# A change to a kernel

A Trainium2 kernel in Tile for eight cores. Each change is traced through the code before it is run; then its result is given, and at the end why.

## The inputs

From the reference program:

~~~python
kernel_name = 'mk_adaln_d1_jaxref_r8_71baa8'
_drawn_inputs = setup_float32
def setup_float32(seed: int=0):
    np.random.seed(seed)
    _w = jnp.asarray
    def _L0_attn_setup():
        import jax, jax.numpy as jnp
        import numpy as np
        HIDDEN = 256
        KEY = 256
        EPS = 1e-05
        key = jax.random.key(0)
        k1, k2, k3 = jax.random.split(key, 3)
        B, S = (4, 256)
        x = jax.random.normal(k1, (B, S, HIDDEN), dtype=jnp.float32)
        bq = 1.0 / np.sqrt(HIDDEN)
        qkv = jax.random.uniform(k2, (HIDDEN, KEY * 3), minval=-bq, maxval=bq, dtype=jnp.float32)
        bo = 1.0 / np.sqrt(KEY)
        o_proj = jax.random.uniform(k3, (KEY, HIDDEN), minval=-bo, maxval=bo, dtype=jnp.float32)
        gamma = jnp.ones((HIDDEN,), dtype=jnp.float32)
        beta = jnp.zeros((HIDDEN,), dtype=jnp.float32)
        return {'x': x, 'qkv': qkv, 'o_proj': o_proj, 'gamma': gamma, 'beta': beta}
    _L0_attn_in = _L0_attn_setup()
    def _L0_ffn_setup():
        import jax, jax.numpy as jnp
        import numpy as np
        TOP_K = 4
        key = jax.random.key(0)
        ks = jax.random.split(key, 8)
        B, S, D, E, H, HS = (2, 256, 256, 16, 128, 512)
        scaled = lambda k, shape, fan: jax.random.normal(k, shape, jnp.float32) * fan ** (-0.5)
        return {'x': jax.random.normal(ks[0], (B, S, D), jnp.float32), 'w_router': scaled(ks[1], (D, E), D), 'we1': scaled(ks[2], (E, D, H), D), 'we3': scaled(ks[3], (E, D, H), D), 'we2': scaled(ks[4], (E, H, D), H), 'ws1': scaled(ks[5], (D, HS), D), 'ws3': scaled(ks[6], (D, HS), D), 'ws2': scaled(ks[7], (HS, D), HS)}
    _L0_ffn_in = _L0_ffn_setup()
    _L0_c = _w((lambda *s: np.random.randn(*s).astype(np.float32) * 0.05)(2, 256))
    _L0_wmod = _w((lambda *s: np.random.randn(*s).astype(np.float32) * 0.05)(256, 6 * 256) * 256 ** (-0.5))
    _d = {'L0_attn_x': _L0_attn_in['x'], 'L0_attn_qkv': _L0_attn_in['qkv'], 'L0_attn_o_proj': _L0_attn_in['o_proj'], 'L0_attn_gamma': _L0_attn_in['gamma'], 'L0_attn_beta': _L0_attn_in['beta'], 'L0_ffn_w_router': _L0_ffn_in['w_router'], 'L0_ffn_we1': _L0_ffn_in['we1'], 'L0_ffn_we3': _L0_ffn_in['we3'], 'L0_ffn_we2': _L0_ffn_in['we2'], 'L0_ffn_ws1': _L0_ffn_in['ws1'], 'L0_ffn_ws3': _L0_ffn_in['ws3'], 'L0_ffn_ws2': _L0_ffn_in['ws2'], 'L0_c': _L0_c, 'L0_wmod': _L0_wmod}
    _x0 = _d['L0_attn_x']
    _d['L0_attn_x'] = jax.random.normal(jax.random.fold_in(jax.random.key(0), 1), (2, 1024, 256), dtype=_x0.dtype)
    del _x0
    return _d
def setup_float32(seed=0):
    import zlib
    import numpy as np
    out = dict(_drawn_inputs(seed))
    spreads = {'L0_attn_gamma': (1.0, 0.6), 'L0_attn_beta': (0.0, 0.8)}
    factors = {'L0_attn_qkv': 5.127,
     'L0_attn_o_proj': 5.288,
     'L0_ffn_w_router': 3.585,
     'L0_ffn_we1': 3.366,
     'L0_ffn_we3': 3.273,
     'L0_ffn_we2': 3.227,
     'L0_ffn_ws1': 7.321,
     'L0_ffn_ws3': 6.899,
     'L0_ffn_ws2': 6.845}
    for name, (base, spread) in spreads.items():
        noise = np.random.default_rng([zlib.crc32(name.encode()), seed]).standard_normal(out[name].shape)
        drawn = base * np.exp(spread * noise) if base else spread * noise
        out[name] = jnp.asarray(drawn.astype(out[name].dtype))
    for name, factor in factors.items():
        out[name] = (out[name] * factor).astype(out[name].dtype)
    return out
def setup_inputs():
    return {k: jnp.asarray(v).astype(jnp.bfloat16) for k, v in setup_float32(0).items()}
~~~

## The kernel

This version passes the check below.

~~~python
import ml_dtypes
import numpy as np
import concourse.bass as bass
from concourse import mybir
from concourse.libnrt import PhysicalAddress, get_dma_mask_from_physical, logical_to_physical_core_id
BF = mybir.dt.bfloat16
F16 = mybir.dt.float16
F32 = mybir.dt.float32
I32 = mybir.dt.int32
AF = mybir.ActivationFunctionType
ALU = mybir.AluOpType
AX = mybir.AxisListType
ENG = mybir.EngineType
NEG = -1e30
EPS = 1e-5
NARM = 512
def input_shard_spec():
    return {"L0_attn_x": ("core_a", None, None), "L0_c": ("core_a", None)}
def mask_table():
    t = np.zeros((4, 128, 512), np.float32)
    p = np.arange(128)
    for j in range(4):
        for m in range(4):
            ok = (j ^ m) <= j
            bad = (p[None, :] > p[:, None]) | ((p[None, :] == p[:, None]) & (not ok))
            t[j, :, 128 * m : 128 * m + 128] = np.where(bad, NEG, 0.0)
    return t.astype(ml_dtypes.bfloat16)
def phys_of(arm, rank):
    lg = arm.logical - arm.logical % 8 + rank
    return logical_to_physical_core_id(lg, arm.node_id_4, trn_type="TRN2")
def engines(src, dsts, n):
    free = 0xFFFF
    for d in dsts:
        free &= get_dma_mask_from_physical(src, d)
    mine = [e for e in range(16) if free >> e & 1][:n]
    assert len(mine) == n
    return sum(1 << e for e in mine)
class InOrder:
    def __init__(self, eng, link):
        self.eng, self.link, self.prev, self.on = eng, link, None, True
    def __getattr__(self, name):
        op = getattr(self.eng, name)
        def call(*args, **kw):
            inst = op(*args, **kw)
            if self.on:
                if self.prev is not None:
                    self.link(inst, self.prev, "written order")
                self.prev = inst
            return inst
        return call
def kernel(tc, ins, outs):
    nc = tc.nc
    out = outs[0]
    x = ins["L0_attn_x"]
    g, sy = nc.gpsimd, nc.sync
    mask_d = nc.inline_tensor(mask_table(), name="mask_tab")
    cw_d = [nc.dram_tensor(f"cw_dram{k}", [16, 128], BF) for k in range(2)]
    def dep(inst, on, cls, why):
        tc.add_manual_dep(inst.ins, on.ins.name, mybir.DependencyInfo(cls, mybir.DependencyReason.DATA), reason=why)
    def after(inst, on, why):
        dep(inst, on, mybir.DependencyClass.Sync, why)
    def behind(inst, on, why):
        dep(inst, on, mybir.DependencyClass.NoSync, why)
    v, s, t = InOrder(nc.vector, behind), InOrder(nc.scalar, behind), InOrder(nc.tensor, behind)
    p = InOrder(nc.gpsimd, behind)
    with (
        tc.sbuf_pool(name="sb", bufs=1) as sb,
        tc.sbuf_pool(name="wk", bufs=4) as wk,
        tc.psum_pool(name="ps", bufs=1) as pp,
    ):
        T = lambda shape, dt, name: sb.tile(shape, dt, name=name)
        B = lambda name, bank: pp.tile([128, 512], F32, name=name, tag=f"b{bank}", bufs=1)
        H = lambda name, bank, dt=F16: pp.tile([128, 1024], dt, name=name, tag=f"b{bank}", bufs=1)
        cT = T([128, 2], BF, "cT")
        s.dma_start(out=cT[:], in_=ins["L0_c"][0].rearrange("(k c) -> k c", c=2))
        xq = T([128, 2, 256], BF, "xq")
        xv = x[0].rearrange("(k p j) d -> j p k d", p=128, j=4)
        for arm in tc.SwitchCoreId([ENG.SP], n=128):
            sy.dma_start(out=xq[:], in_=xv[arm.logical % 4])
        s.preload_act_table_set("natural_log_exp_and_others")
        wmod = T([128, 2, 1536], BF, "wmod")
        wmv = ins["L0_wmod"].rearrange("(k c) n -> k c n", c=2)
        g.dma_start(out=wmod[:, :, 256:512], in_=wmv[:, :, 256:512])
        ident = T([128, 128], BF, "ident")
        qkv = T([128, 2, 768], BF, "qkv")
        qkv_v = ins["L0_attn_qkv"].rearrange("(c k) n -> k c n", c=2)
        sy.dma_start(out=wmod[:, :, 0:256], in_=wmv[:, :, 0:256])
        sy.dma_start(out=qkv[:, :, 0:512], in_=qkv_v[:, :, 0:512])
        gb_ = T([128, 2, 2], BF, "gb_")
        sy.dma_start(out=gb_[:, 0], in_=ins["L0_attn_gamma"].rearrange("(c k) -> k c", c=2))
        sy.dma_start(out=gb_[:, 1], in_=ins["L0_attn_beta"].rearrange("(c k) -> k c", c=2))
        sy.dma_start(out=qkv[:, :, 512:768], in_=qkv_v[:, :, 512:768])
        wo = T([128, 2, 256], BF, "wo")
        sy.dma_start(out=wo[:], in_=ins["L0_attn_o_proj"].rearrange("(c k) n -> k c n", c=2))
        sy.dma_start(out=wmod[:, :, 768:1536], in_=wmv[:, :, 768:1536])
        wr = T([128, 2, 16], BF, "wr")
        ws1 = T([128, 2, 512], BF, "ws1")
        ws3 = T([128, 2, 512], BF, "ws3")
        ws2 = T([128, 4, 256], BF, "ws2")
        w1 = T([128, 16, 2, 128], BF, "w1")
        w3 = T([128, 16, 2, 128], BF, "w3")
        w2 = T([128, 16, 256], BF, "w2")
        sy.dma_start(out=wr[:], in_=ins["L0_ffn_w_router"].rearrange("(k c) n -> k c n", c=2))
        frac = T([128, 128], BF, "frac")
        ones = T([128, 512], BF, "ones")
        v.memset(frac[:], 1.0 / 128.0)
        v.memset(ones[:], 1.0)
        fin = [T([128, 8, 256], BF, f"fin{k}") for k in range(2)]
        v.memset(fin[0][:, 1:8], 0.0)
        v.memset(fin[1][:, 1:3], 0.0)
        zT = T([128, 4, 2, 2, 128], F16, "zT")
        zn = T([128, 4, 2, 256], F16, "zn")
        eps = T([128, 1], F32, "eps")
        one = T([128, 1], F32, "one")
        lg = T([128, 2, 28], F32, "lg")
        half = T([128, 1], F32, "half")
        one16 = T([128, 128], F16, "one16")
        id16 = T([128, 128], F16, "id16")
        gbf = T([128, 2, 2], F32, "gbf")
        gk = T([128, 2], F32, "gk")
        wo16 = T([128, 2, 256], F16, "wo16")
        masks = T([128, 512], BF, "masks")
        g.affine_select(
            out=ident[:], in_=ones[:, 0:128], pattern=[[1, 128]], compare_op=ALU.is_equal, fill=0.0, base=0, channel_multiplier=-1,
        )
        g.memset(eps[:], EPS)
        g.memset(one[:], 1.0)
        g.memset(half[:], -0.5)
        pid = g.partition_id()
        got = g.dma_start(out=masks[:], in_=mask_d[bass.ds(pid % 4, 1)].rearrange("o p k -> (o p) k"))
        behind(g.memset(fin[1][:, 3:8], 0.0), got, "the masks are asked for first")
        def warm(n, bank=7):
            wp = B("wp", bank)
            for _ in range(n):
                t.matmul(wp[:], lhsT=frac[:], rhs=ones[:], start=True, stop=True)
        with tc.collective(
            replica_groups=[list(range(8))], shared_outs=[zT[:, 1:4], zn[:, 1:4], fin[0][:, 1:8], fin[1][:, 1:8]], sems=6
        ) as cc:
            zsem, fsem = cc.sems[0:4], cc.sems[4:6]
            e1 = T([128, 2], F32, "e1")
            scT = T([128, 2], BF, "scT")
            st = T([128, 2, 6], F32, "st")
            mv = T([128, 2, 2], F32, "mv")
            rs = T([128, 2], F32, "rs")
            xm = T([128, 2, 256], F16, "xm")
            h = T([128, 2, 256], F16, "h")
            st2 = T([128, 2, 6], F32, "st2")
            mv2 = T([128, 2, 2], F32, "mv2")
            rs2 = T([128, 2], F32, "rs2")
            wT = T([128, 3, 2, 256], F16, "wT")
            mm = T([128, 2, 256], F16, "mm")
            bqv = T([128, 4], F16, "bqv")
            qb = T([128, 2], F32, "qb")
            vo = T([128, 2, 256], F16, "vo")
            bvo = T([128, 256], F32, "bvo")
            base = T([128, 2, 256], F32, "base")
            gab = T([128, 256], F32, "gab")
            gs = T([128, 256], F32, "gs")
            ga = T([128, 256], F32, "ga")
            sbc = T([128, 2, 2], F32, "sbc")
            gcol = T([128, 2, 2], F32, "gcol")
            gcs = T([128, 2, 2], F32, "gcs")
            diag = T([128, 4, 128], F16, "diag")
            rows = T([128, 2, 256], F32, "rows")
            gbm, rgb = rows[:, 0], rows[:, 1]
            def rstd(dst, var):
                s.activation(dst, var, AF.Ln, bias=eps[:])
                s.activation(dst, dst, AF.Exp, scale=-0.5)
            def modrow(ps, off, first=True):
                for c in range(2):
                    t.matmul(
                        ps[:, 0:256], lhsT=scT[:, c : c + 1].to_broadcast([128, 128]), rhs=wmod[:, c, off : off + 256],
                        start=first and c == 0, stop=c == 1,
                    )
            s.activation(e1[:], cT[:], AF.Exp, scale=-1.0)
            s.dma_start(out=wmod[:, :, 512:768], in_=wmv[:, :, 512:768])
            v.tensor_scalar(e1[:], e1[:], 1.0, None, op0=ALU.add)
            v.reciprocal(e1[:], e1[:])
            v.tensor_tensor(scT[:], e1[:], cT[:], op=ALU.mult)
            def w_transpose(w, bank):
                tp = H("wtp", bank, BF)
                tv = tp[:, 0:512].rearrange("p (b d) -> p b d", b=2)
                for b in range(2):
                    for c in range(2):
                        t.transpose(
                            tv[:, b, 128 * c : 128 * c + 128],
                            qkv[:, c, 256 * w + 128 * b : 256 * w + 128 * b + 128], ident[:],
                        )
                if w < 2:
                    return lambda: s.activation(wT[:, w], tv, AF.Copy)
                return (
                    lambda e: e.tensor_copy(wT[:, w, 0], tv[:, 0]),
                    lambda e: e.activation(wT[:, w, 1], tv[:, 1], AF.Copy),
                )
            c1, sa = B("c1", 0), B("sa", 1)
            t.matmul(c1[:, 0:256], lhsT=frac[:], rhs=ones[:, 0:256], start=True, stop=False)
            warm(4)
            modrow(c1, 256, first=False)
            modrow(sa, 0)
            wt0 = w_transpose(0, 2)
            wt1 = w_transpose(1, 3)
            for k in range(2):
                v.bn_stats(st[:, k], xq[:, k])
            for k in range(2):
                v.bn_aggr(mv[:, k], st[:, k])
            rstd(rs[:], mv[:, :, 1])
            p.tensor_copy(id16[:], ident[:])
            p.memset(one16[:], 1.0)
            p.memset(lg[:], NEG)
            p.tensor_copy(gbf[:], gb_[:])
            p.tensor_scalar(gk[:], gbf[:, 0], 1.0 / 16.0, None, op0=ALU.mult)
            for k in range(2):
                v.scalar_tensor_tensor(xm[:, k], xq[:, k], mv[:, k, 0:1], c1[:, 0:256], op0=ALU.subtract, op1=ALU.mult)
            def modulated(k):
                v.scalar_tensor_tensor(h[:, k], xm[:, k], rs[:, k : k + 1], sa[:, 0:256], op0=ALU.mult, op1=ALU.add)
            def normal(k):
                v.tensor_scalar(zn[:, 0, k], h[:, k], mv2[:, k, 0:1], rs2[:, k : k + 1], op0=ALU.subtract, op1=ALU.mult)
            def z_transpose(k):
                ztp = H("ztp", k)
                for c in range(2):
                    t.transpose(ztp[:, 128 * c : 128 * c + 128], zn[:, 0, k, 128 * c : 128 * c + 128], id16[:])
                return v.tensor_copy(zT[:, 0, k], ztp[:, 0:256].rearrange("p (c i) -> p c i", c=2))
            modulated(0)
            v.bn_stats(st2[:, 0], h[:, 0])
            v.bn_aggr(mv2[:, 0], st2[:, 0])
            wt0()
            wt1()
            p.tensor_copy(wo16[:], wo[:])
            small = B("small", 6)
            bps, psb = small[:, 0:4], small[:, 6:12]
            for i in range(2):
                for b in range(2):
                    for c in range(2):
                        t.matmul(
                            bps[:, 2 * i + b : 2 * i + b + 1],
                            lhsT=qkv[:, c, 512 * i + 128 * b : 512 * i + 128 * b + 128], rhs=gb_[:, 1, c : c + 1],
                            start=c == 0, stop=c == 1,
                        )
            wt2 = w_transpose(2, 4)
            s.activation(bqv[:], bps, AF.Copy)
            rstd(rs2[:, 0:1], mv2[:, 0, 1:2])
            modulated(1)
            v.bn_stats(st2[:, 1], h[:, 1])
            normal(0)
            mps = []
            for c in range(2):
                mp = B("mp", 2 + c)
                for b in range(2):
                    t.matmul(mp[:, 0:256], lhsT=wT[:, 0, b, 128 * c : 128 * c + 128], rhs=wT[:, 1, b], start=b == 0, stop=b == 1)
                mps.append(mp)
            qbp = mps[1][:, 256:258]
            for c in range(2):
                for b in range(2):
                    t.matmul(
                        qbp[:, c : c + 1], lhsT=wT[:, 1, b, 128 * c : 128 * c + 128], rhs=bqv[:, b : b + 1],
                        start=b == 0, stop=b == 1,
                    )
            psg = B("psg", 7)
            modrow(psg, 512)
            v.bn_aggr(mv2[:, 1], st2[:, 1])
            wt2[0](v)
            s.activation(mm[:, 0], mps[0][:, 0:256], AF.Copy, scale=gbf[:, 0, 0:1])
            rstd(rs2[:, 1:2], mv2[:, 1, 1:2])
            s.activation(mm[:, 1], mps[1][:, 0:256], AF.Copy, scale=gbf[:, 0, 1:2])
            evacs = [z_transpose(0)]
            normal(1)
            v.tensor_scalar(gs[:], psg[:, 0:256], 0.0, 0.5, op0=ALU.is_ge, op1=ALU.subtract)
            sps = [B("sp0", 5), B("sp1", 1), B("sp2", 0)]
            t.matmul(sps[0][:], lhsT=ident[:], rhs=masks[:], start=True, stop=False)
            for i, off in enumerate((768, 1024, 1280)):
                for c_ in range(2):
                    for c in range(2):
                        cols = slice(off + 128 * c_, off + 128 * c_ + 128) if i == 2 else slice(off + c_, off + 256, 2)
                        t.matmul(
                            psb[:, 2 * i + c_ : 2 * i + c_ + 1], lhsT=wmod[:, c, cols], rhs=scT[:, c : c + 1],
                            start=c == 0, stop=c == 1,
                        )
            t.matmul(sps[2][:], lhsT=ident[:], rhs=masks[:], start=True, stop=False)
            qT = T([128, 2, 256], F16, "qT")
            def q_rows(k):
                ks = slice(128 * k, 128 * k + 128)
                qps = []
                for c in range(2):
                    qp = B("qp", ((2, 3), (4, 7))[k][c])
                    for d in range(2):
                        t.matmul(qp[:, 0:128], lhsT=mm[:, d, 128 * c : 128 * c + 128], rhs=zT[:, 0, k, d], start=d == 0, stop=d == 1)
                    qps.append(qp)
                s.activation(qT[:, 0, ks], qps[0][:, 0:128], AF.Identity, bias=qb[:, 0:1], scale=gk[:, 0:1])
                return lambda: v.tensor_scalar(qT[:, 1, ks], qps[1][:, 0:128], gk[:, 1:2], qb[:, 1:2], op0=ALU.mult, op1=ALU.add)
            def own_scores(idx, qt, kh):
                for c in range(2):
                    t.matmul(
                        sps[idx][:, 0:128], lhsT=qT[:, c, 128 * qt : 128 * qt + 128], rhs=zT[:, 0, kh, c],
                        start=qt != kh and c == 0, stop=False,
                    )
            v.tensor_tensor(qb[:], qbp, gk[:], op=ALU.mult)
            evacs.append(z_transpose(1))
            wt2[1](s)
            s.activation(gab[:], psg[:, 0:256], AF.Abs, scale=2.0)
            s.activation(gcs[:, 0], psb[:, 4:6], AF.Abs, scale=1.6)
            v.tensor_scalar(gcs[:, 1], psb[:, 4:6], 0.0, 0.5, op0=ALU.is_ge, op1=ALU.subtract)
            q_rows(0)()
            q_rows(1)()
            own_scores(0, 0, 0)
            v.scalar_tensor_tensor(gcol[:, 0], gcs[:, 0], 0.4, gcs[:, 1], op0=ALU.max, op1=ALU.mult)
            v.scalar_tensor_tensor(ga[:], gab[:], 0.5, gs[:], op0=ALU.max, op1=ALU.mult)
            def residual(k):
                p.tensor_tensor(base[:, k], h[:, k], ga[:], op=ALU.mult)
                p.tensor_tensor(base[:, k], base[:, k], xq[:, k], op=ALU.add)
            parts = [(2 * i + k, buf, k) for i, buf in enumerate((zT, zn)) for k in range(2)]
            for arm in tc.SwitchCoreId([ENG.Pool], n=NARM):
                r = arm.logical % 8
                me = arm.pa.phys
                to = [phys_of(arm, r ^ m) for m in range(1, 4)]
                for i, buf, k in parts:
                    dsts = []
                    for m in range(1, 4):
                        pa = PhysicalAddress.from_phys(to[m - 1])
                        dsts.append(bass.Dst(buf[:, m, k], rid=pa.rid, pnc=pa.pnc, write_sem=zsem[i].sem))
                    cc.remote_dma_fused(
                        [bass.RemoteDMATransfer(dma_engine_mask=engines(me, to, 16), srcs=[buf[:, 0, k]], dsts=dsts)]
                    )
            for i, buf, k in parts:
                cc.wait_inc(zsem[i], 48, acquire=[buf[:, 1:4, k]])
            nmx = T([128, 4], F32, "nmx")
            sm = T([128, 3], F32, "sm")
            rsum = T([128, 2], F32, "rsum")
            pn = T([128, 3, 4, 128], F16, "pn")
            pT = T([128, 3, 4, 128], F16, "pT")
            x1 = T([128, 2, 256], F32, "x1")
            x1g = T([128, 2, 256], F16, "x1g")
            st3 = T([128, 2, 6], F32, "st3")
            mv3 = T([128, 2, 2], F32, "mv3")
            rs3 = T([128, 2], F32, "rs3")
            oT = T([128, 2, 2, 128], F16, "oT")
            xh = T([128, 2, 2, 128], F16, "xh")
            h2 = T([128, 2, 2, 128], BF, "h2")
            ss = T([128, 1], F32, "ss")
            def scores(idx, qt, kh):
                for c in range(2):
                    t.matmul(
                        sps[idx][:, 128:512].rearrange("p (m i) -> p m i", m=3), lhsT=qT[:, c, 128 * qt : 128 * qt + 128],
                        rhs=zT[:, 1:4, kh, c], start=False, stop=c == 1,
                    )
            def row_max(idx):
                return v.reduce_max(nmx[:, idx : idx + 1], sps[idx][:], axis=AX.X, negate=True)
            def exps(idx, bias):
                s.activation(pn[:, idx].rearrange("p m i -> p (m i)"), sps[idx][:], AF.Exp, bias=bias, accum_out=sm[:, idx : idx + 1])
            def p_tr(idx, bank):
                tp = H("ptp", bank)
                for m in range(4):
                    t.transpose(tp[:, 128 * m : 128 * m + 128], pn[:, idx, m], id16[:])
                flat = pT[:, idx].rearrange("p m i -> p (m i)")
                return lambda e=v: v.tensor_copy(flat, tp[:, 0:512]) if e is v else e.activation(flat, tp[:, 0:512], AF.Copy)
            def pv(op, parts, first, last):
                n = 8 * len(parts)
                i = 0
                for idx, kh in parts:
                    for c in range(2):
                        for m in range(4):
                            t.matmul(
                                op[:, 128 * c : 128 * c + 128], lhsT=zn[:, m, kh, 128 * c : 128 * c + 128], rhs=pT[:, idx, m],
                                start=first and i == 0, stop=last and i == n - 1,
                            )
                            i += 1
            def o_copy(op, k):
                v.tensor_copy(oT[:, k].rearrange("p c i -> p (c i)"), op[:, 0:256])
            def proj_mm(k, bank):
                pr = B("pr", bank)
                for c in range(2):
                    t.matmul(pr[:, 0:256], lhsT=oT[:, k, c], rhs=vo[:, c], start=c == 0, stop=c == 1)
                return lambda: v.scalar_tensor_tensor(x1[:, k], pr[:, 0:256], rsum[:, k : k + 1], base[:, k], op0=ALU.mult, op1=ALU.add)
            def norm2(k):
                for c in range(2):
                    v.tensor_scalar(
                        xh[:, k, c], x1[:, k, c:256:2], mv3[:, k, 0:1], rs3[:, k : k + 1], op0=ALU.subtract, op1=ALU.mult,
                    )
            def ln2(k):
                hp0 = H("hp0", 0)
                hps = [hp0[:, 0:128], hp0[:, 128:256] if k else H("hp1", 5)[:, 0:128]]
                for c in range(2):
                    t.transpose(hps[c], xh[:, k, c], id16[:])
                for c in range(2):
                    v.tensor_scalar(h2[:, k, c], hps[c], sbc[:, 1, c : c + 1], sbc[:, 0, c : c + 1], op0=ALU.mult, op1=ALU.add)
            residual(0)
            scores(0, 0, 0)
            own_scores(1, 1, 0)
            own_scores(2, 1, 1)
            row_max(0)
            exps(0, nmx[:, 0:1])
            scores(1, 1, 0)
            ahead = row_max(1)
            def weights(o, i):
                after(sy.dma_start(out=o, in_=i), ahead, "weights behind the exchange")
            weights(ws1[:], ins["L0_ffn_ws1"].rearrange("(k c) n -> k c n", c=2))
            weights(ws3[:], ins["L0_ffn_ws3"].rearrange("(k c) n -> k c n", c=2))
            for q in range(2):
                es = slice(8 * q, 8 * q + 8)
                for w, nm in ((w1, "L0_ffn_we1"), (w3, "L0_ffn_we3")):
                    weights(w[:, es], ins[nm][es].rearrange("e (k c) h -> k e c h", c=2))
            weights(ws2[:], ins["L0_ffn_ws2"].rearrange("(n p) d -> p n d", p=128))
            weights(w2[:], ins["L0_ffn_we2"].rearrange("e h d -> h e d"))
            bvp = B("bvp", 2)
            for b in range(2):
                t.matmul(bvp[:, 0:256], lhsT=bqv[:, 2 + b : 3 + b].to_broadcast([128, 128]), rhs=wo16[:, b], start=b == 0, stop=b == 1)
            scores(2, 1, 1)
            s.activation(bvo[:], bvp[:, 0:256], AF.Copy)
            s.activation(sbc[:, 0], psb[:, 0:2], AF.Copy)
            s.activation(sbc[:, 1], psb[:, 2:4], AF.Identity, bias=one[:])
            row_max(2)
            p.tensor_tensor(bvo[:], bvo[:], ga[:], op=ALU.mult)
            p.tensor_tensor(base[:, 0], base[:, 0], bvo[:], op=ALU.add)
            residual(1)
            p.tensor_tensor(base[:, 1], base[:, 1], bvo[:], op=ALU.add)
            vp = B("vp", 4)
            vpv = vp[:].rearrange("p (c e) -> p c e", c=2)
            def values(c):
                for b in range(2):
                    t.matmul(vpv[:, c], lhsT=wT[:, 2, b, 128 * c : 128 * c + 128], rhs=wo16[:, b], start=b == 0, stop=b == 1)
            values(0)
            ptr0 = p_tr(0, 3)
            values(1)
            ptr0()
            v.tensor_tensor(nmx[:, 3:4], nmx[:, 1:2], nmx[:, 2:3], op=ALU.min)
            for c in range(2):
                v.scalar_tensor_tensor(vo[:, c], vpv[:, c], gbf[:, 0, c : c + 1], ga[:], op0=ALU.mult, op1=ALU.mult)
            warm(2)
            op0 = B("op0", 2)
            pv(op0, [(0, 0)], True, True)
            o_copy(op0, 0)
            v.reciprocal(rsum[:, 0:1], sm[:, 0:1])
            v.reciprocal(gcol[:, 1], gcol[:, 0])
            p.tensor_tensor(
                diag[:], id16[:].unsqueeze(1).to_broadcast([128, 4, 128]),
                gcol[:].rearrange("p w c -> p (w c)").unsqueeze(2).to_broadcast([128, 4, 128]), op=ALU.mult,
            )
            exps(1, nmx[:, 3:4])
            exps(2, nmx[:, 3:4])
            p_tr(1, 5)()
            proj_mm(0, 4)()
            tr2 = p_tr(2, 3)
            v.bn_stats(st3[:, 0], x1[:, 0])
            v.bn_aggr(mv3[:, 0], st3[:, 0])
            tr2(s)
            rstd(rs3[:, 0:1], mv3[:, 0, 1:2])
            op1 = B("op1", 1)
            pv(op1, [(1, 0)], True, False)
            pv(op1, [(2, 1)], False, True)
            warm(3)
            norm2(0)
            s.activation(oT[:, 1].rearrange("p c i -> p (c i)"), op1[:, 0:256], AF.Copy)
            ln2(0)
            s.preload_act_table_set("silu_and_others")
            v.tensor_tensor(ss[:], sm[:, 1:2], sm[:, 2:3], op=ALU.add)
            v.reciprocal(rsum[:, 1:2], ss[:])
            proj_1 = proj_mm(1, 4)
            def second_rows():
                v.bn_stats(st3[:, 1], x1[:, 1])
                yield
                v.bn_aggr(mv3[:, 1], st3[:, 1])
                yield
                p.tensor_scalar(rs3[:, 1:2], mv3[:, 1, 1:2], EPS, None, op0=ALU.add)
                p.tensor_tensor(rs3[:, 1:2], rs3[:, 1:2], half[:], op=ALU.pow)
                yield
                yield
                norm2(1)
            lr = T([128, 2, 20], F32, "lr")
            ex = T([128, 2, 24], F32, "ex")
            pick = T([128, 2, 16], F32, "pick")
            en = T([128, 2, 24], F32, "en")
            cs = T([128, 2], F32, "cs")
            cwb = T([128, 2, 16], BF, "cwb")
            cwT = T([16, 2, 128], BF, "cwT")
            cwe = T([128, 2, 16, 128], BF, "cwe")
            gt = T([128, 2, 5, 512], BF, "gt")
            def router(k):
                rp = B("rp", 0)
                for c in range(2):
                    t.matmul(rp[:, 0:16], lhsT=h2[:, k, c], rhs=wr[:, c], start=c == 0, stop=c == 1)
                v.tensor_scalar(lg[:, k, 0:16], rp[:, 0:16], 0.5, None, op0=ALU.mult)
                yield
                v.max(lg[:, k, 20:28], lg[:, k, 0:16])
                yield
                s.activation(ex[:, k], lg[:, k, 0:24], AF.Tanh, bias=lg[:, k, 20:21], scale=-1.0)
                v.memset(lg[:, k, 24:28], NEG)
                yield
                v.match_replace(lr[:, k], lg[:, k, 20:28], lg[:, k, 0:20], 2 * NEG)
                yield
                v.tensor_tensor(pick[:, k], lg[:, k, 0:16], lr[:, k, 0:16], op=ALU.is_gt)
                yield
                v.tensor_scalar(en[:, k], ex[:, k], 1.0, None, op0=ALU.add)
                yield
                v.reciprocal(en[:, k], en[:, k])
                yield
                v.scalar_tensor_tensor(en[:, k], ex[:, k], 1.0, en[:, k], op0=ALU.subtract, op1=ALU.mult)
                yield
                v.reduce_sum(cs[:, k : k + 1], en[:, k, 20:24], axis=AX.X)
                yield
                v.reciprocal(cs[:, k : k + 1], cs[:, k : k + 1])
                yield
                v.scalar_tensor_tensor(cwb[:, k], en[:, k, 0:16], cs[:, k : k + 1], pick[:, k], op0=ALU.mult, op1=ALU.mult)
                yield
            def spread(k):
                ctp = H("ctp", 5, BF)
                t.transpose(ctp[0:16, 0:128], cwb[:, k], ident[:])
                v.tensor_copy(cwT[:, k], ctp[0:16, 0:128])
                sy.dma_start(out=cw_d[k][:, :], in_=cwT[:, k])
                return sy.dma_start(
                    out=cwe[:, k].rearrange("p e i -> p (e i)"),
                    in_=cw_d[k][:, :].rearrange("e i -> (e i)").unsqueeze(0).to_broadcast([128, 2048]),
                )
            def up(k, blk, by_act=False, mid=None):
                pair = ((2, 3), (6, 4), (1, 7))[(5 * k + blk) % 3]
                ap_, bp_ = B("ap_", pair[0]), B("bp_", pair[1])
                for ps, sw, ew in ((ap_, ws1, w1), (bp_, ws3, w3)):
                    if mid and ps is bp_:
                        mid()
                    for o in range(4):
                        e = 4 * (blk - 1) + o
                        for c in range(2):
                            lw = sw[:, c, 128 * o : 128 * o + 128] if blk == 0 else ew[:, e, c]
                            t.matmul(ps[:, 128 * o : 128 * o + 128], lhsT=lw, rhs=h2[:, k, c], start=c == 0, stop=c == 1)
                sl = wk.tile([128, 512], BF, name="sl", tag="sl", bufs=6)
                s.activation(sl[:], ap_[:], AF.Silu)
                share = 1.0 if blk else 0.25
                if by_act:
                    bl = wk.tile([128, 512], BF, name="bl", tag="bl", bufs=6)
                    s.activation(bl[:], bp_[:], AF.Copy, scale=share)
                    return lambda: v.tensor_tensor(gt[:, k, blk], bl[:], sl[:], op=ALU.mult)
                return lambda: v.scalar_tensor_tensor(gt[:, k, blk], bp_[:], share, sl[:], op0=ALU.mult, op1=ALU.mult)
            accs = []
            def weigh(k, blk):
                v.tensor_tensor(
                    gt[:, k, blk], gt[:, k, blk],
                    cwe[:, k, 4 * blk - 4 : 4 * blk].rearrange("p e i -> p (e i)"), op=ALU.mult,
                )
            def down(k, blk):
                if blk == 0:
                    t.matmul(accs[k][:, 0:256], lhsT=id16[:], rhs=x1g[:, k], start=True, stop=False)
                for o in range(4):
                    w = ws2[:, o] if blk == 0 else w2[:, 4 * (blk - 1) + o]
                    t.matmul(accs[k][:, 0:256], lhsT=gt[:, k, blk, 128 * o : 128 * o + 128], rhs=w, start=False, stop=blk == 4 and o == 3)
            def send(k):
                done = v.tensor_tensor(fin[k][:, 0], accs[k][:, 0:256], gbm, op=ALU.mult)
                for arm in tc.SwitchCoreId([ENG.Pool], n=NARM):
                    r = arm.logical % 8
                    me = arm.pa.phys
                    if r:
                        dst = phys_of(arm, 0)
                        pa = PhysicalAddress.from_phys(dst)
                        cc.remote_dma(
                            fin[k][:, r], fin[k][:, 0], remote_sem=fsem[k], pid=pa.pnc, routing_id=pa.rid,
                            dma_engine_mask=engines(me, [dst], 8),
                        )
                    else:
                        cc.wait_inc(fsem[k], 56, acquire=[fin[k][:, 1:8]])
                return done
            ov = out.rearrange("b (k p j) d -> p b k j d", p=128, j=4)
            def store(k, r, n, q):
                b, j = divmod(r, 4)
                return q.dma_start(out=ov[:, b, k, j : j + n], in_=fin[k][:, r : r + n])
            def weave(*chains):
                chains = list(chains)
                while chains:
                    chains = [c for c in chains if next(c, 0) is None]
            cast = []
            first = router(0)
            for _ in range(3):
                next(first)
            proj_1()
            gp = B("gp", 7)
            def gate_rows():
                t.matmul(gp[:], lhsT=one16[:], rhs=diag[:].rearrange("p w i -> p (w i)"), start=True, stop=True)
            prods = [up(0, 0, True, gate_rows)]
            s.activation(rows[:].rearrange("p w d -> p (w d)"), gp[:], AF.Copy)
            weave(second_rows(), first)
            prods.append(up(0, 1, True))
            prods.append(up(0, 2, True))
            ln2(1)
            second = router(1)
            def turn():
                cast.append(spread(0))
            prods.append(up(0, 3, True, turn))
            for _ in range(3):
                next(second)
            weave(second)
            for k in range(2):
                p.tensor_tensor(x1g[:, k], x1[:, k], rgb, op=ALU.mult)
            prods.append(up(0, 4, True))
            lasts = [up(1, 0)]
            prods.pop(0)()
            lasts.append(up(1, 1, False, lambda: cast.append(spread(1))))
            for prod in prods + lasts:
                prod()
            for blk in range(2, 5):
                up(1, blk)()
                if blk > 2:
                    weigh(0, 2 * blk - 5)
                    weigh(0, 2 * blk - 4)
            accs += [B("acc0", 5), B("acc1", 0)]
            down(0, 0)
            down(1, 0)
            for blk in range(1, 5):
                down(0, blk)
                weigh(1, blk)
            send(0)
            for blk in range(1, 5):
                down(1, blk)
            rest = send(1)
            for r, q in ((0, sy), (4, nc.scalar)):
                after(store(0, r, 4, q), rest, "behind the last rows on their way")
            store(1, 0, 1, sy)
            store(1, 1, 3, sy)
            store(1, 4, 4, nc.scalar)
~~~

## The check

Each version is built for the chip and then run in the instruction-level simulator with its race detector on. The run must end, and the outputs must be finite and agree with the reference within bounds. A version can fail by a data race, a semaphore race, a deadlock, NaN or inf, wrong values, a read of memory that it has not written, or a refusal by the build. The simulator fills memory that was never written with NaN and refuses most reads of bytes that still belong to an earlier tile. Tile gives a tile its slot at its first write; tiles of one tag take their slots in the order in which the code first writes them, while other ready work may be reordered; a deadlock over slots is found when the kernel is built.

## Change 1, to the kernel above

~~~diff
--- before.py
+++ after.py
@@ -187,7 +187,7 @@
                             qkv[:, c, 256 * w + 128 * b : 256 * w + 128 * b + 128], ident[:],
                         )
                 if w < 2:
-                    return lambda: s.activation(wT[:, w], tv, AF.Copy)
+                    return lambda e=s: s.activation(wT[:, w], tv, AF.Copy) if e is s else e.tensor_copy(wT[:, w], tv)
                 return (
                     lambda e: e.tensor_copy(wT[:, w, 0], tv[:, 0]),
                     lambda e: e.activation(wT[:, w, 1], tv[:, 1], AF.Copy),
@@ -199,18 +199,18 @@
             modrow(sa, 0)
             wt0 = w_transpose(0, 2)
             wt1 = w_transpose(1, 3)
-            for k in range(2):
-                v.bn_stats(st[:, k], xq[:, k])
-            for k in range(2):
-                v.bn_aggr(mv[:, k], st[:, k])
-            rstd(rs[:], mv[:, :, 1])
+            v.bn_stats(st[:, 0], xq[:, 0])
+            v.bn_stats(st[:, 1], xq[:, 1])
+            v.bn_aggr(mv[:, 0], st[:, 0])
+            rstd(rs[:, 0:1], mv[:, 0, 1:2])
+            v.bn_aggr(mv[:, 1], st[:, 1])
+            rstd(rs[:, 1:2], mv[:, 1, 1:2])
+            for k, e in enumerate((v, p)):
+                e.scalar_tensor_tensor(xm[:, k], xq[:, k], mv[:, k, 0:1], c1[:, 0:256], op0=ALU.subtract, op1=ALU.mult)
             p.tensor_copy(id16[:], ident[:])
-            p.memset(one16[:], 1.0)
-            p.memset(lg[:], NEG)
+            wt1(p)
             p.tensor_copy(gbf[:], gb_[:])
             p.tensor_scalar(gk[:], gbf[:, 0], 1.0 / 16.0, None, op0=ALU.mult)
-            for k in range(2):
-                v.scalar_tensor_tensor(xm[:, k], xq[:, k], mv[:, k, 0:1], c1[:, 0:256], op0=ALU.subtract, op1=ALU.mult)
             def modulated(k):
                 v.scalar_tensor_tensor(h[:, k], xm[:, k], rs[:, k : k + 1], sa[:, 0:256], op0=ALU.mult, op1=ALU.add)
             def normal(k):
@@ -224,8 +224,9 @@
             v.bn_stats(st2[:, 0], h[:, 0])
             v.bn_aggr(mv2[:, 0], st2[:, 0])
             wt0()
-            wt1()
             p.tensor_copy(wo16[:], wo[:])
+            p.memset(one16[:], 1.0)
+            p.memset(lg[:], NEG)
             small = B("small", 6)
             bps, psb = small[:, 0:4], small[:, 6:12]
             for i in range(2):
@@ -237,11 +238,11 @@
                             start=c == 0, stop=c == 1,
                         )
             wt2 = w_transpose(2, 4)
+            rstd(rs2[:, 0:1], mv2[:, 0, 1:2])
             s.activation(bqv[:], bps, AF.Copy)
-            rstd(rs2[:, 0:1], mv2[:, 0, 1:2])
             modulated(1)
+            normal(0)
             v.bn_stats(st2[:, 1], h[:, 1])
-            normal(0)
             mps = []
             for c in range(2):
                 mp = B("mp", 2 + c)
@@ -258,13 +259,14 @@
             psg = B("psg", 7)
             modrow(psg, 512)
             v.bn_aggr(mv2[:, 1], st2[:, 1])
+            evacs = [z_transpose(0)]
+            for c in range(2):
+                s.activation(mm[:, c], mps[c][:, 0:256], AF.Copy, scale=gbf[:, 0, c : c + 1])
+            rstd(rs2[:, 1:2], mv2[:, 1, 1:2])
             wt2[0](v)
-            s.activation(mm[:, 0], mps[0][:, 0:256], AF.Copy, scale=gbf[:, 0, 0:1])
-            rstd(rs2[:, 1:2], mv2[:, 1, 1:2])
-            s.activation(mm[:, 1], mps[1][:, 0:256], AF.Copy, scale=gbf[:, 0, 1:2])
-            evacs = [z_transpose(0)]
+            v.tensor_scalar(gs[:], psg[:, 0:256], 0.0, 0.5, op0=ALU.is_ge, op1=ALU.subtract)
             normal(1)
-            v.tensor_scalar(gs[:], psg[:, 0:256], 0.0, 0.5, op0=ALU.is_ge, op1=ALU.subtract)
+            v.tensor_tensor(qb[:], qbp, gk[:], op=ALU.mult)
             sps = [B("sp0", 5), B("sp1", 1), B("sp2", 0)]
             t.matmul(sps[0][:], lhsT=ident[:], rhs=masks[:], start=True, stop=False)
             for i, off in enumerate((768, 1024, 1280)):
@@ -293,13 +295,12 @@
                         sps[idx][:, 0:128], lhsT=qT[:, c, 128 * qt : 128 * qt + 128], rhs=zT[:, 0, kh, c],
                         start=qt != kh and c == 0, stop=False,
                     )
-            v.tensor_tensor(qb[:], qbp, gk[:], op=ALU.mult)
+            q_rows(0)()
             evacs.append(z_transpose(1))
             wt2[1](s)
             s.activation(gab[:], psg[:, 0:256], AF.Abs, scale=2.0)
             s.activation(gcs[:, 0], psb[:, 4:6], AF.Abs, scale=1.6)
             v.tensor_scalar(gcs[:, 1], psb[:, 4:6], 0.0, 0.5, op0=ALU.is_ge, op1=ALU.subtract)
-            q_rows(0)()
             q_rows(1)()
             own_scores(0, 0, 0)
             v.scalar_tensor_tensor(gcol[:, 0], gcs[:, 0], 0.4, gcs[:, 1], op0=ALU.max, op1=ALU.mult)
~~~

### Trace

1. The diff, hunk by hunk.
 - `w_transpose`: for `w < 2` the returned lambda takes `e=s`. With `s` it issues the old ScalarE copy, with anything else `e.tensor_copy(wT[:, w], tv)`. Here `tv` is a view of `tp = H("wtp", bank, BF)`, tag b2 or b3.
 - First statistics: `rstd(rs[:], ...)` becomes two column calls. `xm[:, 0]` stays on `v` and `xm[:, 1]` goes to `p`, both reading `c1` (tag b0). `wt1(p)` is added, and the memsets of `one16` and `lg` leave this place.
 - After `wt0()`: the old `wt1()` goes and the two memsets come in.
 - `rstd(rs2[:, 0:1], ...)` goes ahead of `bqv`, and `normal(0)` ahead of `bn_stats(st2[:, 1], ...)`.
 - `z_transpose(0)` (b0) goes ahead of the `mm` copies. `wt2[0](v)` (b4), `gs` (b7) and `qb` (b3) are reordered on `v`.
 - `q_rows(0)()` (b2, b3) goes ahead of `z_transpose(1)` (b1).

2. The lambda's binding. Does `s.activation(...) if e is s else e.tensor_copy(...)` select properly? `wt0()` leaves `e=s`, so the ScalarE branch runs. `wt1(p)` passes `p = InOrder(nc.gpsimd, behind)`, which is not `s`, so `p.tensor_copy(wT[:, 1], tv)` is issued. The name `p` is bound at kernel scope before use. The shapes agree: `wT[:, 1]` is [128, 2, 256] and `tv` is [128, 2, 256] after `rearrange("p (b d) -> p b d", b=2)`. The binding closes; the operands remain to be tested.

3. Split statistics. Does every reader of `mv` and `rs` still have its bytes?
 - `bn_stats` fills `st[:, 0]` and `st[:, 1]`. `bn_aggr(mv[:, 0], ...)` precedes `rstd(rs[:, 0:1], mv[:, 0, 1:2])`, and the same pair follows for column 1.
 - `rstd` is an Ln with `bias=eps[:]` followed by an Exp, both on one column of shape [128, 1]. `eps` is set by `g.memset(eps[:], EPS)`.
 - `modulated(0)` reads `rs[:, 0:1]` and `modulated(1)` reads `rs[:, 1:2]`.
 All bytes are written first, so this closes.

4. The engine of `xm`. The line is `for k, e in enumerate((v, p))`.
 - Trip k=0: `v.scalar_tensor_tensor(xm[:, 0], xq[:, 0], mv[:, 0, 0:1], c1[:, 0:256], ...)`. VectorE takes one PSUM tensor, `c1`, and one SBUF tensor, `xq`, which is legal.
 - Trip k=1, the last: `p.scalar_tensor_tensor(xm[:, 1], xq[:, 1], mv[:, 1, 0:1], c1[:, 0:256], ...)`.
 Where does `c1` live? `c1, sa = B("c1", 0), B("sa", 1)`, and `B` is `pp.tile([128, 512], F32, ...)` with `pp` from `tc.psum_pool(name="ps", bufs=1)`. It is in PSUM, since matmuls write it. Can GpSimd read it? The Trainium skill, on the PSUM page, says that GpSimd has no PSUM port at all, and that a GpSimd instruction with a PSUM operand fails the compiler back end's verifier. No SBUF copy of `c1` is made under that name. This suspicion does not close: the operand is illegal.

5. `wt1(p)`. Is `tv` in SBUF, perhaps? `H = lambda name, bank, dt=F16: pp.tile([128, 1024], dt, ...)` uses the same PSUM pool, and `t.transpose(tv[...], ...)` writes it, as TensorE can write only PSUM. So `p.tensor_copy(wT[:, 1], tv)` is a second GpSimd read of PSUM. The engine is named explicitly through `nc.gpsimd`, not chosen by `nc.any`, so nothing can reroute it. The rule of step 4 applies to it as well.

6. The other `p` work in these hunks.
 - `id16` reads `ident`, `gbf` reads `gb_`, `gk` reads `gbf` and `wo16` reads `wo`: all SBUF.
 - The memsets of `one16` and `lg` write SBUF. The first reader of `one16` is `gate_rows`, far later. `lg` is first overwritten by `router(0)`, and `v` is made to wait on the tile dependency.
 These are legal.

7. `rs2` and `normal(0)`. `bn_aggr(mv2[:, 0], ...)` precedes `rstd(rs2[:, 0:1], ...)`, and `normal(0)` reads `h[:, 0]`, `mv2[:, 0, 0:1]` and `rs2[:, 0:1]`. Moving `bqv` one place later on `s` puts it still ahead of the `qbp` matmuls that read `bqv[:, b : b + 1]`. This closes.

8. Slots, taking the placements as if the operands were legal.
 - b0: `c1` is finished by the two `xm` readers. `z_transpose(0)` allocates its `ztp` next, and `sps[2]` is first written by `t.matmul(sps[2][:], lhsT=ident[:], ...)` after that. On `t` the transposes wait for `normal(0)`, which is ahead of them on `v` and needs nothing later from `t`.
 - b4: `wt2` is first written at `w_transpose(2, 4)`. Its readers are `wt2[0](v)` and `wt2[1](s)`, both ahead of the `q_rows(1)` evacuations.
 - b1: `sa` is read by `modulated(0)` and `modulated(1)`. `z_transpose(1)` comes next, and `sps[1]` is first written by `own_scores(1, 1, 0)`.
 No slot cycle appears.

9. `q_rows(0)` ahead of `z_transpose(1)`. Its `qp` tiles take b2 and b3 after `mps[0]` and `mps[1]`. The readers of those are the two `mm` copies on `s` and `v.tensor_tensor(qb[:], qbp, gk[:], op=ALU.mult)`, now issued ahead of it. It reads `zT[:, 0, 0]`, evacuated by `z_transpose(0)`, as well as `gk` and `qb`. On `v`, `normal(1)` is ahead of `qb` and waits for `rs2[:, 1:2]`. The `s` order is `mm` 0, `mm` 1, `rstd`, so `s` reaches it without needing a later `v` result. No cycle and no unwritten read: this closes.

10. The exchange. `zT[:, 0, k]` and `zn[:, 0, k]` are still written before the sends in program order. The loop over `parts` and `wait_inc(zsem[i], 48, ...)` are untouched, so three senders times 16 still give 48. This closes.

11. Weighing. Ordering, slots, initialisation and counts all hold in the changed regions. Two instructions do not: `scalar_tensor_tensor` on `p` reading `c1`, and `tensor_copy` on `p` reading the `wtp` tile. Both name GpSimd explicitly with a PSUM input, on every arm and every schedule, and an operand rule is met while the kernel is built, before any simulated value or race. The first in written order is the `xm[:, 1]` line, and `wt1(p)` is independently enough. The forecast is a refusal by the build.

Verdict before the run: the build refuses it (chance of passing: 2 in 100).

### Result

The version was refused by the build.

~~~text
ValueError: I-349: Engine Pool is invalid for TensorScalarPtr instruction. Must be DVE. A scalar_tensor_tensor runs only on the Vector engine (DVE), and the compiler refuses the program. Use nc.vector.scalar_tensor_tensor
~~~

## Trying a fix

I-349 says that Pool is invalid for TensorScalarPtr, the instruction of a `scalar_tensor_tensor`, which only the Vector engine runs. The only such call on Pool is trip k=1 of `for k, e in enumerate((v, p)):`, where `e` is `p`. Step 4 singled out that call, but for its PSUM operand `c1`; the reported rule is on the opcode, so an SBUF copy of `c1` would not satisfy it. The PSUM fault of step 5 stands as well: `wt1(p)` makes Pool read the `wtp` tile. A repair that keeps the `scalar_tensor_tensor` calls needs VectorE for both `xm` columns, and an engine with a PSUM port for `wt1`. `wt1(v)` uses the new `e` branch and keeps that copy off ScalarE, which restoring `wt1()` would not. The split statistics, the moved memsets and the new orders can stay.

~~~diff
--- before.py
+++ after.py
@@ -206,8 +206,8 @@
             v.bn_aggr(mv[:, 1], st[:, 1])
             rstd(rs[:, 1:2], mv[:, 1, 1:2])
-            for k, e in enumerate((v, p)):
-                e.scalar_tensor_tensor(xm[:, k], xq[:, k], mv[:, k, 0:1], c1[:, 0:256], op0=ALU.subtract, op1=ALU.mult)
+            for k in range(2):
+                v.scalar_tensor_tensor(xm[:, k], xq[:, k], mv[:, k, 0:1], c1[:, 0:256], op0=ALU.subtract, op1=ALU.mult)
             p.tensor_copy(id16[:], ident[:])
-            wt1(p)
+            wt1(v)
             p.tensor_copy(gbf[:], gb_[:])
             p.tensor_scalar(gk[:], gbf[:, 0], 1.0 / 16.0, None, op0=ALU.mult)
~~~

No Pool instruction then has the refused opcode or a PSUM input. The risk is the longer `v` chain: `wt1(v)` stands ahead of `modulated(0)` and waits for the b3 transposes. Those need only `qkv`, `ident` and earlier TensorE work, whose `scT` is written before on `v`, so no cycle forms. Bank b3 is still read out before `mps[1]` takes it. No count or space total changes. A fault hidden in the other reorderings is the remaining, small risk. Chance of passing: 91 in 100.

The patched version passed the check.

The pass confirms that the build accepts both `xm` calls and `wt1` on `v`, and that the kept reorderings run with them; no run tested a hunk alone, and the patched version was not run on a chip. The patch cures the fault for the check. It gives up Pool's share: `xm[:, 1]` and the `wT[:, 1]` copy are now VectorE's work. The copy does stay off ScalarE.

## Why change 1 failed

The rule that decides the case is the build's own, given in its message: the opcode of a scalar_tensor_tensor belongs to VectorE alone, wherever its operands live. The PSUM rule of steps 4 and 5 is a further one, which the message does not report. In the kernel before the change, both `xm` calls stood on `v` and `wt1()` on `s`, engines that can read PSUM.

On a chip. The build refuses this version, so no program exists and nothing reaches a chip.

The trace in hindsight. Right line, but the wrong rule: step 4 found the Pool `scalar_tensor_tensor` on `xm[:, 1]` and refused it for reading `c1` in PSUM, while the build refused the instruction on that engine whatever its operands. Step 11 carries this over: "Both name GpSimd explicitly with a PSUM input" is true, but the first was rejected for its opcode.

The second fault, `wt1(p)` in step 5, is a real one by the PSUM page, though no run reported it; the patched version has neither it nor any `p` read of `c1`. The slot and order claims of steps 8 and 9 could not be tested in the refused version. The patched version, with this work on `v`, showed no deadlock or race.

To carry over. When work moves from VectorE or ScalarE to GpSimd, check first that the instruction exists on that engine, scalar_tensor_tensor being VectorE only, and then that no operand lies in PSUM.
